# A change to a kernel

A Trainium2 kernel in Tile for eight cores. Each change is traced through the code before it is run; then its result is given, and at the end why.

## The inputs

From the reference program:

~~~python
kernel_name = 'mk_conv_seq_d2_conv_nchw384_93e2cc'
def setup_float32(seed: int = 0):
    np.random.seed(seed)
    _w = jnp.asarray
    def _rec_inputs():
        import jax
        import jax.numpy as jnp
        _gk = jax.random.key(0)
        x = 7.572e-06 + 1 * jax.random.normal(jax.random.fold_in(_gk, 1), (32, 384, 28, 28), jnp.float32)
        return x
    x = _rec_inputs()
    def _L0_conv_setup():
        import jax, jax.numpy as jnp
        import numpy as np
        C = 384
        H = 4 * C
        EPS_LN = 1e-06
        EPS_GRN = 1e-06
        key = jax.random.key(0)
        ks = jax.random.split(key, 8)
        x = jax.random.normal(ks[0], (32, C, 28, 28), dtype=jnp.float32)
        dw_w = jax.random.normal(ks[1], (C, 1, 7, 7), dtype=jnp.float32) * 0.02
        dw_b = jnp.zeros((C,), dtype=jnp.float32)
        ln_g = jnp.ones((C,), dtype=jnp.float32)
        ln_b = jnp.zeros((C,), dtype=jnp.float32)
        w1 = jax.random.normal(ks[2], (C, H), dtype=jnp.float32) * 0.02
        b1 = jnp.zeros((H,), dtype=jnp.float32)
        grn_g = jnp.zeros((H,), dtype=jnp.float32)
        grn_b = jnp.zeros((H,), dtype=jnp.float32)
        w2 = jax.random.normal(ks[3], (H, C), dtype=jnp.float32) * 0.02
        b2 = jnp.zeros((C,), dtype=jnp.float32)
        return {'x': x, 'dw_w': dw_w, 'dw_b': dw_b, 'ln_g': ln_g, 'ln_b': ln_b, 'w1': w1, 'b1': b1, 'grn_g': grn_g, 'grn_b': grn_b, 'w2': w2, 'b2': b2}
    _L0_conv_all = _L0_conv_setup()
    _L0_conv_in = {k: v for k, v in _L0_conv_all.items() if k in ('dw_w', 'dw_b', 'ln_g', 'ln_b', 'w1', 'b1', 'grn_g', 'grn_b', 'w2', 'b2', )}
    del _L0_conv_all
    def _L1_conv_setup():
        import jax, jax.numpy as jnp
        import numpy as np
        B, C, H, W_SP = (32, 384, 64, 64)
        R = 8
        STD = 0.02
        key = jax.random.key(0)
        ks = jax.random.split(key, 6)
        return {'x': jax.random.normal(ks[0], (B, C, H, W_SP), dtype=jnp.float32), 'W1': jax.random.normal(ks[1], (R, C), dtype=jnp.float32) * STD, 'W2_1': jax.random.normal(ks[2], (R, C // R), dtype=jnp.float32) * STD, 'W2_2': jax.random.normal(ks[3], (R,), dtype=jnp.float32) * STD, 'W3': jax.random.normal(ks[4], (R, C), dtype=jnp.float32) * STD, 'Wfc': jax.random.normal(ks[5], (C, 3 * R), dtype=jnp.float32) * STD}
    _L1_conv_all = _L1_conv_setup()
    _L1_conv_in = {k: v for k, v in _L1_conv_all.items() if k in ('W1', 'W2_1', 'W2_2', 'W3', 'Wfc', )}
    del _L1_conv_all
    return {
        "x": x,
        "L0_conv_dw_w": _L0_conv_in["dw_w"],
        "L0_conv_dw_b": _L0_conv_in["dw_b"],
        "L0_conv_ln_g": _L0_conv_in["ln_g"],
        "L0_conv_ln_b": _L0_conv_in["ln_b"],
        "L0_conv_w1": _L0_conv_in["w1"],
        "L0_conv_b1": _L0_conv_in["b1"],
        "L0_conv_grn_g": _L0_conv_in["grn_g"],
        "L0_conv_grn_b": _L0_conv_in["grn_b"],
        "L0_conv_w2": _L0_conv_in["w2"],
        "L0_conv_b2": _L0_conv_in["b2"],
        "L1_conv_W1": _L1_conv_in["W1"],
        "L1_conv_W2_1": _L1_conv_in["W2_1"],
        "L1_conv_W2_2": _L1_conv_in["W2_2"],
        "L1_conv_W3": _L1_conv_in["W3"],
        "L1_conv_Wfc": _L1_conv_in["Wfc"],
    }
def setup_inputs():
    return {k: jnp.asarray(v).astype(jnp.bfloat16) for k, v in setup_float32(0).items()}
~~~

## The kernel

This version passes the check below.

~~~python
from concourse import mybir, bass, masks
from concourse.libnrt import PhysicalAddress, get_dma_mask_from_physical, logical_to_physical_core_id
BF = mybir.dt.bfloat16
F32 = mybir.dt.float32
U32 = mybir.dt.uint32
ET = mybir.EngineType
ACT = mybir.ActivationFunctionType
ALU = mybir.AluOpType
AX = mybir.AxisListType
G8 = [list(range(8))]
def input_shard_spec():
    a = ("core_a", "core_b", "hbm")
    return {"L0_conv_dw_w": (a, None, None, None), "L0_conv_dw_b": (a,)}
def kernel(tc, ins, outs):
    nc = tc.nc
    x, out = ins["x"], outs[0]
    xf = x[:, :, :, :].rearrange("n c h w -> n c (h w)")
    of = out[:, :, :, :].rearrange("n c h w -> n c (h w)")
    pid_s = nc.sync.partition_id()
    T0 = logical_to_physical_core_id(0, 0)
    MASK = [0] + [get_dma_mask_from_physical(logical_to_physical_core_id(r, 0), T0) for r in range(1, 8)]
    with (
        tc.sbuf_pool(name="per", bufs=1) as per,
        tc.tile_pool(name="dr", bufs=1, space=bass.MemoryType.DRAM) as dr,
        tc.sbuf_pool(name="lnp", bufs=2) as lnp,
        tc.sbuf_pool(name="lny", bufs=1) as lny,
        tc.psum_pool(name="pmm", bufs=2) as pmm,
        tc.psum_pool(name="pm2", bufs=1) as pm2,
        tc.psum_pool(name="psm", bufs=2) as psm,
        tc.manual_schedule(engines={ET.PE, ET.DVE, ET.Activation, ET.Pool, ET.SP}),
    ):
        vs = dr.tile([48, 640], BF, name="vs")
        yrt = per.tile([128, 10976], BF, name="yrt")
        yr = [yrt[:, 2688 * k:2688 * k + 2688].rearrange("p (r b c) -> p r b c", r=8, b=7) for k in range(4)]
        xrt = per.tile([128, 4, 3, 784], BF, name="xrt")
        xres = [xrt[:, k, :, :] for k in range(4)]
        ident = per.tile([128, 128], BF, name="ident")
        sel = per.tile([128, 112], BF, name="sel")
        neghalf = per.tile([128, 7], F32, name="neghalf")
        warm = per.tile([128, 1], F32, name="warm")
        half = per.tile([128, 12], F32, name="half")
        ones = per.tile([128, 128], F32, name="ones")
        w1 = per.tile([128, 3, 1536], BF, name="w1")
        w2 = per.tile([128, 12, 384], BF, name="w2")
        b2t = per.tile([128, 5], F32, name="b2t")
        prm = per.tile([128, 45], F32, name="prm")
        gbb = per.tile([128, 12], BF, name="gbb")
        b1, gg = prm[:, 0:12], prm[:, 12:24]
        big = [0]
        def bank2():
            big[0] = (big[0] + 1) % 3
            if big[0]:
                return pmm.tile([128, 2, 512], F32, name="pm", tag="mm")
            return pm2.tile([128, 2, 512], F32, name="pn", tag="m2")
        lng, lnb, b2 = prm[:, 36:39], prm[:, 39:42], prm[:, 42:45]
        aT = per.tile([128, 3, 3, 8], BF, name="aT")
        fc = per.tile([128, 3, 24], BF, name="fc")
        fcT = per.tile([8, 3, 384], BF, name="fcT")
        scl = per.tile([8, 3], F32, name="scl")
        w22 = per.tile([8, 1], BF, name="w22")
        pv = per.tile([48, 128], BF, name="pv")
        aW = per.tile([8, 3, 384], BF, name="aW")
        w21 = per.tile([8, 48], BF, name="w21")
        def ln_stats(k):
            st = lnp.tile([128, 7, 6], F32, name="st")
            mv = lnp.tile([128, 7, 2], F32, name="mv")
            rs = lnp.tile([128, 7], F32, name="rs")
            for b in range(7):
                nc.vector.bn_stats(out=st[:, b, :], in_=yr[k][:, :, b, :])
                yield
            for b in range(7):
                nc.vector.bn_aggr(out=mv[:, b, :], in_=st[:, b, :])
            nc.vector.tensor_scalar_add(rs[:], mv[:, :, 1], 1e-6)
            nc.gpsimd.tensor_tensor(out=rs[:, 0:4], in0=rs[:, 0:4], in1=neghalf[:, 0:4], op=ALU.pow)
            nc.gpsimd.tensor_tensor(out=rs[:, 4:7], in0=rs[:, 4:7], in1=neghalf[:, 4:7], op=ALU.pow)
            yield mv, rs
        def ln_norm(k, mv, rs):
            yn = lny.tile([128, 7, 8, 48], BF, name="yn")
            for b in range(7):
                nc.vector.tensor_scalar(out=yn[:, b, :, :], in0=yr[k][:, :, b, :], scalar1=mv[:, b, 0:1], scalar2=rs[:, b:b + 1],
                                        op0=ALU.subtract, op1=ALU.mult)
            return yn
        def ln_t(yn, ynT, i, dve, pt=None):
            ynf = yn[:].rearrange("p b r c -> p b (r c)")
            (b0, nb_), j = ((0, 4), (4, 3))[i // 3], i % 3
            if pt is None:
                pt = psm.tile([128, 448], F32, name="pt2", tag="s")
            for b in range(nb_):
                nc.tensor.matmul(pt[:, 112 * b:112 * b + 112], ynf[:, b0 + b, 128 * j:128 * j + 128], sel[:], start=True, stop=True)
            o, i_ = ynT[:, j, 112 * b0:112 * (b0 + nb_)], pt[:, 0:112 * nb_]
            if dve:
                nc.vector.tensor_scalar(out=o, in0=i_, scalar1=lng[:, j:j + 1], scalar2=lnb[:, j:j + 1], op0=ALU.mult, op1=ALU.add)
            else:
                nc.scalar.activation(out=o, in_=i_, func=ACT.Identity, bias=lnb[:, j:j + 1], scale=lng[:, j:j + 1])
        early = tc.sbuf_pool(name="early", bufs=1)
        with early as ea, tc.collective(replica_groups=G8, shared_outs=yr, sems=3, stream="x") as cx:
            dw = ea.tile([48, 7, 7], BF, name="dw")
            dwb = ea.tile([48, 1], BF, name="dwb")
            vt = ea.tile([48, 640], BF, name="vt")
            xr = [ea.tile([96, 4, 784], BF, name=f"xr{k}") for k in range(4)]
            TG = (16, 16, 16)
            T = [ea.tile([113, n, 384], BF, name=f"T{i}") for i, n in enumerate(TG)]
            TC = [(T[i], c) for i, n in enumerate(TG) for c in range(n)]
            xTf = [ea.tile([113, 336 * n], BF, name=f"xT{i}") for i, n in enumerate((8, 8, 8, 8))]
            xT = [v[:].rearrange("p (c n b) -> p c n b", c=48, b=7) for v in xTf]
            ys = [ea.tile([128, n, 7, 48], BF, name=f"y{i}") for i, n in enumerate((8, 8, 8, 8))]
            junk = ea.tile([128, 512], BF, name="junk")
            one = ea.tile([128, 1], BF, name="one")
            v0 = vs[:]
            def load_x(k, n2, eng, pid):
                eng.dma_start(out=xr[k][48 * n2:48 * n2 + 48, :, :],
                              in_=xf[8 * k + n2:8 * k + 8:2, bass.ds(pid * 48, 48), :].rearrange("m c f -> c m f"))
            def load_T(i, hi, eng):
                c0 = sum(TG[:i])
                src = bass.AP(v0.tensor, v0.offset + c0 * 640 + 128, [[1, 28], [640, TG[i]], [1, 256]])
                eng.dma_start(out=T[i][28 * hi:28 * hi + 28, :, 128 - 32 * hi:384 - 32 * hi], in_=src)
            def load_Tb(i, eng):
                c0 = sum(TG[:i])
                eng.dma_start(out=T[i][112:113, :, 128:256], in_=vs[c0:c0 + TG[i], 512:640].unsqueeze(0))
            def clear_T(i, eng):
                for e0, e1 in ((0, 128), (288, 384)):
                    eng.memset(T[i][0:112, :, :].bitcast(F32)[:, :, e0 // 2:e1 // 2], 0.0)
            nc.sync.dma_start(out=dw[:], in_=ins["L0_conv_dw_w"][:, 0, :, :])
            nc.scalar.dma_start(out=dwb[:], in_=ins["L0_conv_dw_b"][:].unsqueeze(1))
            nc.vector.memset(warm[:], 0.0)
            nc.vector.memset(one[:], 1.0)
            nc.vector.memset(junk[:].bitcast(F32), 0.0)
            nc.vector.memset(vt[:, 0:512].bitcast(F32), 0.0)
            clear_T(0, nc.vector)
            nc.vector.tensor_copy(vt[:, 156:156 + 224].rearrange("p (i j) -> p i j", j=32)[:, :, 0:7], dw[:])
            nc.vector.tensor_copy(vt[:, 512:640], dwb[:].to_broadcast([48, 128]))
            clear_T(1, nc.vector)
            nc.vector.memset(xTf[0][96:113, :].bitcast(U32), 0x3F803F80)
            masks.make_identity(nc, ident[:])
            clear_T(2, nc.gpsimd)
            nc.scalar.activation(out=warm[:], in_=warm[:], func=ACT.Gelu)
            def spin(n):
                p = bank2()
                for _ in range(n):
                    nc.tensor.matmul(p[:, 0, :], junk[:, 0:128], junk[:], start=True, stop=True)
            load_x(0, 0, nc.sync, pid_s)
            nc.scalar.copy(xTf[1][96:113, :], one[96:113, :].to_broadcast([17, 2688]))
            nc.sync.dma_start(out=vs[:], in_=vt[:])
            load_x(0, 1, nc.sync, pid_s)
            load_x(1, 0, nc.sync, pid_s)
            load_x(1, 1, nc.sync, pid_s)
            for i in range(3):
                for hi in range(4):
                    load_T(i, hi, nc.sync)
            for k in range(2, 4):
                load_x(k, 0, nc.sync, pid_s)
                load_x(k, 1, nc.sync, pid_s)
            r0 = 0
            for nm, n in (("b1", 12), ("grn_g", 12), ("grn_b", 12), ("ln_g", 3), ("ln_b", 3), ("b2", 3)):
                nc.gpsimd.dma_start(out=pv[r0:r0 + n, :], in_=ins["L0_conv_" + nm][:].rearrange("(j p) -> j p", p=128))
                r0 += n
            for i in range(3):
                load_Tb(i, nc.gpsimd)
            nc.gpsimd.memset(sel[:], 1.0)
            nc.gpsimd.affine_select(out=sel[:].rearrange("p (a b) -> p a b", a=4), in_=sel[:].rearrange("p (a b) -> p a b", a=4),
                                    pattern=[[32, 4], [1, 28]], compare_op=ALU.is_equal, fill=0.0, base=-127, channel_multiplier=1)
            nc.gpsimd.memset(neghalf[:], -0.5)
            nc.gpsimd.memset(half[:], 0.5)
            nc.gpsimd.memset(b2t[:], 0.0)
            nc.gpsimd.memset(ones[:], 1.0)
            nc.gpsimd.memset(scl[:], 1.0)
            nc.gpsimd.dma_start(out=fc[:], in_=ins["L1_conv_Wfc"][:, :].rearrange("(j p) r -> p j r", p=128))
            nc.gpsimd.dma_start(out=aW[:, 0, :], in_=ins["L1_conv_W1"][:, :])
            nc.gpsimd.dma_start(out=aW[:, 2, :], in_=ins["L1_conv_W3"][:, :])
            nc.gpsimd.dma_start(out=w21[:], in_=ins["L1_conv_W2_1"][:, :])
            nc.gpsimd.dma_start(out=w22[:], in_=ins["L1_conv_W2_2"][:].unsqueeze(1))
            def xpose(k, m):
                if m % 2:
                    pt = psm.tile([128, 512], F32, name="px", tag="s")[0:112, :]
                else:
                    pt = bank2()[0:112, 0, :]
                pt = pt.bitcast(BF)[:, 0:672].rearrange("p (b c) -> p b c", b=7)
                for b in range(7):
                    nc.tensor.transpose(pt[:, b, :], xr[k][:, m, 112 * b:112 * b + 112], ident[0:96, 0:96])
                o = xT[k][0:112, :, 2 * m:2 * m + 2, :]
                o, i_ = o.rearrange("p c n b -> p n c b"), pt.rearrange("p b (n c) -> p n c b", n=2)
                if m % 2 == 0 and k < 3:
                    nc.vector.tensor_copy(o, i_)
                else:
                    nc.scalar.copy(o, i_)
            def conv(o, c, i):
                Tc, cc = TC[c]
                xc = xT[i][:, c, :, :]
                nc.tensor.matmul(o, Tc[:, cc, 128:256], xc, start=True, stop=False)
                nc.tensor.matmul(o[:, :, 0:6], Tc[0:112, cc, 256:384], xc[0:112, :, 1:7], start=False, stop=False)
                nc.tensor.matmul(o[:, :, 1:7], Tc[0:112, cc, 0:128], xc[0:112, :, 0:6], start=False, stop=True)
            def convp(i, c0):
                split = i < 2 and c0 == 32
                pc = None if split else bank2()
                for g in range(2):
                    pg = psm.tile([128, 512], F32, name="pc", tag="s")[:, 0:448] if split else pc[:, g, 0:448]
                    c1 = c0 + 8 * g
                    for ci in range(8):
                        conv(pg[:, 56 * ci:56 * ci + 56].rearrange("p (n b) -> p n b", b=7), c1 + ci, i)
                    o, i_ = ys[i][:, :, :, c1:c1 + 8].rearrange("p n b c -> p c (n b)"), pg.rearrange("p (c m) -> p c m", c=8)
                    if i == 1:
                        nc.vector.tensor_copy(o, i_)
                    else:
                        nc.scalar.copy(o, i_)
            def exch(k, src, sem):
                return cx.remote_dma_broadcast_einops(yr[k].rearrange("p r b c -> p r (b c)"), src.rearrange("p s b c -> p s (b c)"),
                                                      remote_sem=sem, rearrange="R p S e -> S p R e")
            def prep(i):
                if i == 0:
                    pp = psm.tile([128, 45], BF, name="pp", tag="s")
                    nc.tensor.transpose(pp[:], pv[0:45, :], ident[0:45, 0:45])
                    nc.vector.tensor_copy(prm[:], pp[:])
                    nc.vector.tensor_copy(gbb[:], pp[:, 24:36])
                elif i == 4:
                    pa = psm.tile([128, 3, 3, 8], BF, name="pa", tag="s")
                    for s in range(3):
                        for j in range(3):
                            nc.tensor.transpose(pa[:, s, j, :], aW[:, s, 128 * j:128 * j + 128], ident[0:8, 0:8])
                    nc.vector.tensor_copy(aT[:], pa[:])
                else:
                    s = i - 1
                    pf = psm.tile([8, 3, 128], BF, name="pf", tag="s")
                    for j in range(3):
                        nc.tensor.transpose(pf[:, j, :], fc[:, j, 8 * s:8 * s + 8], ident[:])
                    nc.vector.tensor_copy(fcT[:, s, :].rearrange("p (j c) -> p j c", j=3), pf[:])
            spin(11)
            for k in range(2):
                for m in range(4):
                    xpose(k, m)
            spin(3)
            am = aW[:, 1, :].rearrange("p (r g) -> p r g", g=48)
            nc.gpsimd.tensor_copy(am, w21[:].unsqueeze(1).to_broadcast([8, 8, 48]))
            nc.gpsimd.affine_select(out=am, in_=am, pattern=[[-1, 8], [0, 48]], compare_op=ALU.is_equal, fill=0.0, base=0, channel_multiplier=1)
            nc.gpsimd.tensor_copy(scl[:, 1:2], w22[:])
            for i in range(2, 4):
                nc.gpsimd.memset(xTf[i][96:113, :].bitcast(U32), 0x3F803F80)
            for c0 in range(0, 32, 16):
                convp(0, c0)
                convp(1, c0)
            prep(0)
            convp(0, 32)
            n0 = exch(0, ys[0][:], cx.sems[0])
            convp(1, 32)
            n1 = exch(1, ys[1][:], cx.sems[1])
            pid_g = nc.gpsimd.partition_id()
            nc.gpsimd.dma_start(out=w1[:], in_=ins["L0_conv_w1"][:, :].rearrange("(j p) f -> p j f", p=128))
            nc.gpsimd.dma_start(out=w2[:], in_=ins["L0_conv_w2"][:, :].rearrange("(j p) f -> p j f", p=128))
            for k in range(4):
                nc.gpsimd.dma_start(out=xres[k], in_=xf[bass.ds(pid_g + 8 * k, 1), :, :].rearrange("n (j c) f -> c (n j) f", j=3))
            for k, m in ((2, 0), (2, 1), (2, 2), (2, 3), (3, 0), (3, 1)):
                xpose(k, m)
            convp(2, 0)
            xpose(3, 2)
            xpose(3, 3)
            cx.wait_inc(cx.sems[0], n0, acquire=[yr[0]])
            r = list(ln_stats(0))[-1]
            cx.wait_inc(cx.sems[1], n1, acquire=[yr[1]])
            st1 = ln_stats(1)
            for _ in range(3):
                next(st1)
            yn = ln_norm(0, *r)
            yT = lnp.tile([128, 3, 784], BF, name="ynT")
            convp(2, 16)
            convp(2, 32)
            n2 = exch(2, ys[2][:], cx.sems[2])
            convp(3, 0)
            convp(3, 16)
            ln_t(yn, yT, 0, True)
            ln_t(yn, yT, 1, True)
            convp(3, 32)
            for i in range(2, 6):
                ln_t(yn, yT, i, i % 2 == 0, bank2()[:, 0, :] if i > 3 else None)
            n2 += exch(3, ys[3][:], cx.sems[2])
            cx.wait_inc(cx.sems[2], n2, acquire=[yr[2], yr[3]])
        with (
            tc.sbuf_pool(name="late", bufs=2, reuse_waits="tile") as la,
            tc.sbuf_pool(name="gp", bufs=9, reuse_waits="tile") as gp,
            tc.sbuf_pool(name="zp", bufs=5, reuse_waits="tile") as zp,
            tc.sbuf_pool(name="land", bufs=1, reuse_waits="tile") as lp,
        ):
            lda = [lp.tile([128, 7, 784], BF, name=f"ld{j}")[:] for j in range(3)]
            ldb = [yrt[:, 0:5488], yrt[:, 5488:10976], xrt[:, 0:3, :, :].rearrange("p k j f -> p (k j f)")[:, 0:5488]]
            ldb = [v.rearrange("p (n f) -> p n f", n=7) for v in ldb]
            ja = lp.tile([128, 784], BF, name="ja")
            jd = lp.tile([128, 784], BF, name="jd")
            LAG = (3, 3, 5, 5)
            SQA = ((1, 3, 5, 8), (2, 3, 4, 6, 7, 8), (2, 3, 4, 6, 7, 8), (2, 3, 4, 6, 10))
            G = [[None] * 4 for _ in range(4)]
            ss = [None] * 4
            w2s = [None] * 4
            z = [[None] * 3 for _ in range(4)]
            stt = [None] * 4
            pm = [None]
            pend = []
            mid = {}
            PX = ((0, 400), (400, 656), (656, 784))
            zsteps = set()
            def mlp1(k, f, ynT):
                if f == 0:
                    ss[k] = la.tile([128, 12], F32, name="ss")
                if f % 3 == 0:
                    G[k][f // 3] = gp.tile([128, 3, 784], BF, name="G")
                g = G[k][f // 3][:, f % 3, :]
                p = bank2() if k == 0 else pmm.tile([128, 2, 512], F32, name="pm", tag="mm")
                for h, j in [(h, j) for h in range(2) for j in range(3)] if (k, f) == (0, 0) else [(h, j) for j in range(3) for h in range(2)]:
                    nc.tensor.matmul(p[:, h, 0:392], w1[:, j, 128 * f:128 * f + 128], ynT[:, j, 392 * h:392 * h + 392],
                                     start=(j == 0), stop=(j == 2))
                nc.scalar.activation(out=g.rearrange("p (h q) -> p h q", h=2), in_=p[:, :, 0:392], func=ACT.Gelu, bias=b1[:, f:f + 1], scale=1.0)
                if f in SQA[k]:
                    nc.scalar.activation(out=ja[:], in_=g, func=ACT.Square, accum_out=ss[k][:, f:f + 1])
                else:
                    pend.append(lambda: nc.vector.tensor_tensor_reduce(out=jd[:], in0=g, in1=g, scale=1.0, scalar=0.0, op0=ALU.mult, op1=ALU.add,
                                                                       accum_out=ss[k][:, f:f + 1]))
            def grn_pow(k, gx, f0, f1):
                if 0 not in gx:
                    gx[0] = la.tile([128, 12], F32, name="gx")
                nc.gpsimd.tensor_tensor(out=gx[0][:, f0:f1], in0=ss[k][:, f0:f1], in1=half[:, f0:f1], op=ALU.pow)
            def grn(k, gx):
                pg = psm.tile([128, 12], F32, name="pg", tag="s")
                nc.tensor.matmul(pg[:], ones[:], gx[:], start=True, stop=True)
                mg = la.tile([128, 1], F32, name="mg")
                nc.vector.tensor_reduce(out=mg[:], in_=pg[:], axis=AX.X, op=ALU.add)
                nc.vector.tensor_scalar(out=mg[:], in0=mg[:], scalar1=1.0 / 1536, scalar2=1e-6, op0=ALU.mult, op1=ALU.add)
                nc.vector.reciprocal(mg[:], mg[:])
                sc = la.tile([128, 12], F32, name="sc")
                nc.vector.scalar_tensor_tensor(out=sc[:], in0=gx[:], scalar=mg[:], in1=gg, op0=ALU.mult, op1=ALU.mult)
                nc.vector.tensor_scalar_add(sc[:], sc[:], 1.0)
                w2s[k] = la.tile([128, 12, 384], BF, name="w2s")
                def scale(f0, f1):
                    for f in range(f0, f1):
                        nc.vector.tensor_scalar(out=w2s[k][:, f, :], in0=w2[:, f, :], scalar1=sc[:, f:f + 1], scalar2=None, op0=ALU.mult)
                scale(0, 9 if k == 3 else 12)
                if k == 3:
                    at(12 * 4 + 6, lambda: scale(9, 12))
            def p2(k, j):
                if (k, j) in ((2, 2), (3, 1), (3, 2)):
                    return pmm.tile([128, 2, 512], F32, name="pm", tag="mm")
                return pm2.tile([128, 2, 512], F32, name="pn", tag="m2")
            def mlp2(k, c):
                j, q = c // 4, c % 4
                if c == 0:
                    stt[k] = la.tile([128, 3, 5], F32, name="stt")
                if q == 0:
                    pm[0] = p2(k, j)
                p = pm[0]
                if (k, j) == (3, 2):
                    if q > 1:
                        pm[0] = p2(3, 3 - q) if q == 3 else p2(3, 1)
                    a, b = PX[max(q - 1, 0)]
                    for f in (range(6 * q, 6 * q + 6) if q < 2 else range(12)):
                        nc.tensor.matmul(pm[0][:, 0, 0:b - a], w2s[k][:, f, 128 * j:128 * j + 128], G[k][f // 3][:, f % 3, a:b],
                                         start=(f == 0), stop=(f == 11))
                    return
                for i, (f, h) in enumerate([(f, h) for f in range(3 * q, 3 * q + 3) for h in range(2)]):
                    if (k, c, i) in mid:
                        mid[k, c, i]()
                    nc.tensor.matmul(p[:, h, 0:392], w2s[k][:, f, 128 * j:128 * j + 128], G[k][f // 3][:, f % 3, 392 * h:392 * h + 392],
                                     start=(f == 0), stop=(f == 11))
            def stat_dve(k, j):
                z[k][j] = zp.tile([128, 784], F32, name="z")
                zj = z[k][j][:]
                if (k, j) != (3, 2):
                    nc.vector.tensor_tensor_reduce(out=zj.rearrange("p (h q) -> p h q", h=2), in0=pm[0][:, :, 0:392],
                                                   in1=xres[k][:, j, :].rearrange("p (h q) -> p h q", h=2), scale=1.0,
                                                   scalar=-3.0e38, op0=ALU.add, op1=ALU.max, accum_out=stt[k][:, 1, j:j + 1])
                    nc.vector.tensor_reduce(out=stt[k][:, 2, j:j + 1], in_=zj, axis=AX.X, op=ALU.min)
            def stat_act(k, j):
                nc.scalar.activation(out=ja[:], in_=z[k][j][:], func=ACT.Copy, scale=1.0 / 784, accum_out=stt[k][:, 0, j:j + 1])
            def stat_px(h):
                a, b = PX[h]
                zh, t = z[3][2][:, a:b], stt[3]
                src, dst = 2 + h, (3, 4, 2)[h]
                nc.vector.tensor_tensor_reduce(out=zh, in0=pm[0][:, 0, 0:b - a], in1=xres[3][:, 2, a:b], scale=1.0,
                                               scalar=t[:, 1, src:src + 1] if h else -3.0e38, op0=ALU.add, op1=ALU.max,
                                               accum_out=t[:, 1, dst:dst + 1])
                nc.scalar.activation(out=ja[:, a:b], in_=zh, func=ACT.Copy, scale=1.0 / 784, accum_out=t[:, 0, dst:dst + 1])
                nc.vector.tensor_scalar(out=jd[:, a:b], in0=zh, scalar1=0.0, scalar2=t[:, 2, src:src + 1] if h else 3.0e38, op0=ALU.add, op1=ALU.min,
                                        accum_out=t[:, 2, dst:dst + 1])
            def gate_a(k):
                sb = la.tile([128, 3, 5], BF, name="sb")
                n = 5 if k == 3 else 3
                nc.vector.tensor_tensor(out=sb[:, :, 0:n], in0=stt[k][:, :, 0:n], in1=b2t[:, 0:n].unsqueeze(1).to_broadcast([128, 3, n]), op=ALU.add)
                pc = psm.tile([128, 8], F32, name="pcm", tag="s")
                for s in range(3):
                    m = n if s == 0 else 3
                    for j in range(m):
                        nc.tensor.matmul(pc[0:8, s:s + 1], aT[:, s, min(j, 2), :], sb[:, s, j:j + 1], start=(j == 0), stop=(j == m - 1))
                cb = la.tile([8, 3], BF, name="cb")
                nc.vector.tensor_tensor(out=cb[:], in0=pc[0:8, 0:3], in1=scl[:], op=ALU.mult)
                return cb
            def gate_b(k, cb):
                pl = psm.tile([128, 8], F32, name="pl", tag="s")
                for j in range(3):
                    for s in range(3):
                        nc.tensor.matmul(pl[:, j:j + 1], fcT[:, s, 128 * j:128 * j + 128], cb[:, s:s + 1], start=(s == 0), stop=(s == 2))
                lg = la.tile([128, 3], F32, name="lg")
                nc.vector.tensor_tensor(out=lg[:], in0=pl[:, 0:3], in1=b2t[:, 0:3], op=ALU.add)
                if k < 2:
                    nc.vector.tensor_scalar(out=lg[:], in0=lg[:], scalar1=0.5, scalar2=None, op0=ALU.mult)
                return lg, [la.tile([128, 784], BF, name=f"o{j}") for j in range(3)]
            def sigm(k, j, lg, o):
                zj = z[k][j][:]
                if k < 2:
                    nc.scalar.activation(out=zj, in_=zj, func=ACT.Tanh, bias=lg[:, j:j + 1], scale=0.5)
                    return
                for a, b in ((0, 392), (392, 784)) if (k, j) == (3, 0) else ((0, 784),):
                    nc.scalar.activation(out=o[j][:, a:b], in_=zj[:, a:b], func=ACT.Sigmoid, bias=lg[:, j:j + 1], scale=1.0)
            def affine(k, j, o):
                nc.vector.tensor_scalar(out=o[j][:], in0=z[k][j][:], scalar1=0.5, scalar2=0.5, op0=ALU.mult, op1=ALU.add)
            def gather(k, o):
                ld = ldb if k == 2 else lda
                ns = (3, 3, 4, 5)[k]
                if k == 3:
                    parts = [(0, 0, 392, 0), (0, 392, 784, 0), (1, 0, 784, 1), (2, 0, 392, 2), (2, 392, 784, 3)]
                else:
                    parts = [(j, 0, 784, j) for j in range(3)]
                with tc.collective(replica_groups=G8, shared_outs=ld, sems=ns, stream=f"g{k % 2}", alternate_barrier_sems=True) as cg:
                    for arm in tc.SwitchCoreId([ET.Pool, ET.SP], n=128):
                        rank = arm.logical % 8
                        base = arm.logical - rank
                        t0 = PhysicalAddress.from_phys(logical_to_physical_core_id(base, 0), node_id=0)
                        mask = get_dma_mask_from_physical(arm.pa.phys, t0.phys)
                        if rank:
                            for j, a, b, sm in parts:
                                cg.remote_dma(ld[j][:, rank - 1, a:b], o[j][:, a:b], remote_sem=cg.sems[ns - 1 if k > 1 and rank == 1 else sm],
                                              pid=t0.pnc, routing_id=t0.rid, dma_engine_mask=mask)
                        else:
                            cg.wait_entry_barrier(synchronizes=ld)
                            for j in range(3):
                                nc.sync.dma_start(out=of[8 * k, 128 * j:128 * j + 128, :], in_=o[j][:])
                            def store(j, r0, r1, a, b):
                                nc.sync.dma_start(out=of[8 * k + r0:8 * k + r1, 128 * j:128 * j + 128, a:b].rearrange("n c f -> c n f"),
                                                  in_=ld[j][:, r0 - 1:r1 - 1, a:b])
                            n = [get_dma_mask_from_physical(logical_to_physical_core_id(base + r, 0), t0.phys).bit_count() for r in range(8)]
                            r0 = 1
                            if k > 1:
                                r0 = 2
                                cg.wait_inc(cg.sems[ns - 1], len(parts) * n[1], acquire=[ld[j][:, 0:1, :] for j in range(3)])
                                for j in range(3):
                                    store(j, 1, 2, 0, 784)
                            for i, (j, a, b, sm) in enumerate(parts):
                                if i + 1 < len(parts) and parts[i + 1][3] == sm:
                                    continue
                                m = sum(p[3] == sm for p in parts)
                                a = 0 if m > 1 else a
                                cg.wait_inc(cg.sems[sm], m * sum(n[r0:8]), acquire=[ld[j][:, r0 - 1:7, a:b]])
                                store(j, r0, 8, a, b)
            hooks = {}
            def at(t, fn):
                hooks.setdefault(t, []).append(fn)
            LN = {}
            def sched_ln(k, t0, n, t1, t2):
                def start():
                    LN[k] = [st1 if k == 1 else ln_stats(k), None, None, None]
                def stat_step():
                    LN[k][1] = next(LN[k][0])
                def norm():
                    LN[k][2] = ln_norm(k, *LN[k][1])
                    LN[k][3] = lnp.tile([128, 3, 784], BF, name="ynT")
                at(t0, start)
                for i in range(5 if k == 1 else 8):
                    at(t0 + i // n, stat_step)
                at(t1, norm)
                for i in range(6):
                    zsteps.add(t2 + i // 2)
                    at(t2 + i // 2, lambda i=i: ln_t(LN[k][2], LN[k][3], i, i % 2 == 0))
            LN[0] = [None, None, None, yT]
            for i, t in ((1, 0), (2, 4), (3, 11), (4, 13)):
                at(t, lambda i=i: prep(i))
            sched_ln(1, 0, 8, 3, 7)
            for k in range(4):
                e = 12 * (k + 1)
                gx = {}
                for f0, f1, t0 in ((0, 6, 7), (6, 9, 10), (9, 11, 11), (11, 12, 11)):
                    at(e - 12 + t0, lambda k=k, gx=gx, f0=f0, f1=f1: grn_pow(k, gx, f0, f1))
                at(e + 1, lambda k=k, gx=gx: grn(k, gx[0]))
                d0 = e + LAG[k]
                for j in range(3):
                    if (k, j) != (3, 2):
                        at(d0 + 4 * j + 3, lambda k=k, j=j: stat_dve(k, j))
                        zsteps.add(d0 + 4 * j + 3)
                        at(d0 + 4 * j + 4, lambda k=k, j=j: stat_act(k, j))
                    else:
                        at(d0 + 4 * j + 1, lambda: (stat_dve(3, 2), stat_px(0)))
                        at(d0 + 4 * j + 2, lambda: stat_px(1))
                        at(d0 + 4 * j + 3, lambda: stat_px(2))
                if k < 2:
                    sched_ln(k + 2, e + 3, 2, e + 7, e + 8)
                g0 = d0 + (13, 13, 13, 12)[k]
                ob = {}
                def ga(k=k, ob=ob):
                    ob[0] = gate_a(k)
                def gb(k=k, ob=ob):
                    ob[1] = gate_b(k, ob[0])
                if k == 2:
                    mid[3, 1, 5] = ga
                    mid[3, 2, 2] = gb
                else:
                    at(g0, ga)
                    at(g0 + (k < 3), gb)
                for j in range(3):
                    at(d0 + (14, 14, 14, 12)[k] + j * (k < 2), lambda k=k, j=j, ob=ob: sigm(k, j, *ob[1]))
                    if k < 2:
                        at(d0 + 15 + j, lambda k=k, j=j, ob=ob: affine(k, j, ob[1][1]))
                at(d0 + (17, 17, 14, 12)[k], lambda k=k, ob=ob: gather(k, ob[1][1]))
            at(12 * 4 + 2, lambda: nc.scalar.activation(out=warm[:], in_=warm[:], func=ACT.Sigmoid))
            for t in range(12 * 5 + LAG[3] + 1):
                if t < 48:
                    mlp1(t // 12, t % 12, LN[t // 12][3][:])
                if t not in zsteps:
                    while pend:
                        pend.pop(0)()
                for k in range(4):
                    if 0 <= t - 12 * (k + 1) - LAG[k] < 12:
                        mlp2(k, t - 12 * (k + 1) - LAG[k])
                if t == 12:
                    pb2 = psm.tile([128, 16], F32, name="pb2", tag="s")
                    for j in range(3):
                        for f in range(12):
                            nc.tensor.matmul(pb2[:, j:j + 1], w2[:, f, 128 * j:128 * j + 128], gbb[:, f:f + 1], start=(f == 0), stop=(f == 11))
                    nc.vector.tensor_tensor(out=b2t[:, 0:3], in0=pb2[:, 0:3], in1=b2, op=ALU.add)
                for fn in hooks.get(t, ()):
                    fn()
                while pend:
                    pend.pop(0)()
~~~

## The check

Each version is built for the chip and then run in the instruction-level simulator with its race detector on. The run must end, and the outputs must be finite and agree with the reference within bounds. A version can fail by a data race, a semaphore race, a deadlock, NaN or inf, wrong values, a read of memory that it has not written, or a refusal by the build. The simulator fills memory that was never written with NaN and refuses most reads of bytes that still belong to an earlier tile. Tile gives a tile its slot at its first write; tiles of one tag take their slots in the order in which the code first writes them, while other ready work may be reordered; a deadlock over slots is found when the kernel is built.

## Change 1, to the kernel above

~~~diff
--- before.py
+++ after.py
@@ -283,7 +283,7 @@
             ldb = [v.rearrange("p (n f) -> p n f", n=7) for v in ldb]
             ja = lp.tile([128, 784], BF, name="ja")
             jd = lp.tile([128, 784], BF, name="jd")
-            LAG = (3, 3, 5, 5)
+            LAG = (4, 4, 5, 5)
             SQA = ((1, 3, 5, 8), (2, 3, 4, 6, 7, 8), (2, 3, 4, 6, 7, 8), (2, 3, 4, 6, 10))
             G = [[None] * 4 for _ in range(4)]
             ss = [None] * 4
~~~

### Trace

1. The diff has one hunk. `LAG` goes from (3, 3, 5, 5) to (4, 4, 5, 5). It moves, for k=0 and k=1, every step computed from `d0 = e + LAG[k]`: `mlp2`, `stat_dve`, `stat_act`, gates, `sigm`, `affine` and `gather`. It also moves the members of `zsteps` that come from `stat_dve`. Touched by timing only, among others: tags G, z, w2s, stt, lg, o*, "m2", "s", streams g0/g1. No shape changes.

2. New times. k=0: e=12, d0=16, `mlp2` at 16..27. k=1: e=24, d0=28, `mlp2` at 28..39. k=2 stays at 41..52 and k=3 at 53..64. The loop is range(66), so step 65 still exists. No two batches overlap, so `pm[0]` is not overwritten: `stat_dve(0, 2)` falls at 27, after `mlp2(0, 11)` at 27 and before `mlp2(1, 0)` at 28.

3. Does G (bufs=9) still find slots? The tenth tile, G[2][1], is first written at t=27. It replaces G[0][0], last read by `mlp2(0, 8)` at t=24. G[3][0] at 36 replaces G[0][3], read last at 27. G[3][1] at 39 replaces G[1][0], read last at 36. Every release precedes the write in program order.

4. z (bufs=5): writes at 19, 23, 27, 31, 35, 39, then 44, 48, 52. The sixth (39) needs z[0][0], last read by `affine` at 31. The ninth (52) needs z[1][0], read last at 43. w2s[2] at 37 needs w2s[0], done at 27; w2s[3] at 49 needs w2s[1], done at 39. stt[2] at 44 needs stt[0], read at 29; stt[3] at 56 needs stt[1], read at 41. All have room.

5. Gates. k=0: `stat_act(0, 2)` at 28, ga 29, gb 30, `sigm` 30..32, `affine` 31..33, `gather` 33. At 30 gb is registered before `sigm`; at 33 `affine` is registered before `gather`. k=1: 40, 41, 42, 42..44, 43..45, 45. Same order holds.

6. Does `gather` on Pool change place against `grn_pow`? k=2 pows fall at 31, 34, 35, 35, with gather 0 moving from 32 to 33. k=3 pows fall at 43, 46, 47, 47, with gather 1 moving from 44 to 45. The Pool order is unchanged. `xres[0]` and `xres[1]` are read by 39, before gather 2 lands over them at 55.

7. `zsteps`. Old members from `stat_dve`: 18, 22, 26, 30, 34, 38. New: 19, 23, 27, 31, 35, 39. The others are 7-9, 20-22, 32-34, and for k=2, 3: 44, 48, 52, 56, 60. What does membership do? `if t not in zsteps:` flushes `pend` before `mlp2` and before the hooks; a member step flushes only in the final `while pend:`, after `for fn in hooks.get(t, ())`.

8. What hook at 23 or 35 reads something pending? `grn_pow` for k=1 has entry (11, 12, 11): `at(e - 12 + t0, ...)` = 24 - 12 + 11 = 23. It reads `ss[k][:, f0:f1]` = ss[1][:, 11:12]. The writer is `mlp1(1, 11)` at t=23. Since 11 is not in SQA[1] = (2, 3, 4, 6, 7, 8), the write is the `tensor_tensor_reduce` lambda in `pend`. As 23 is now in `zsteps`, that lambda is issued only after the hooks. Pool's `pow` is thus traced before any write of column 11.

9. Is the column covered otherwise? `ss[k] = la.tile(...)` has no memset, and other columns are written singly through `accum_out`. Columns 9 and 10 are flushed at 21 and 22, so the (9, 11) call is fine. Column 11 of ss[1] is not written. Dependencies follow program order, so the reader cannot wait for a later writer; the reduce is instead held behind the read.

10. k=2 repeats it: t=35 is a member, 11 is not in SQA[2], and ss[2][:, 11:12] is read early. For k=0 (t=11) and k=3 (t=47) neither step is a member, so the flush comes first. The other pow calls, (0, 6) at 19 and 31 and (6, 9) at 22 and 34, read columns 0 to 5 and 6 to 8, whose writes were issued in earlier steps.

11. How does it show? The `late` pool follows the closed `early` pool, so these bytes are either never written (NaN) or still an earlier tile's. The read itself is of a tile column without a writer, met at `grn_pow(1)` well before any output or gather. The other steps closed. A refused read is the forecast; NaN travelling through `gx` into `w2s[1]` is the second possibility.

Verdict before the run: it reads memory that it has not written, or goes out of bounds (chance of passing: 4 in 100).

### Result

The version read memory that it had not written, or went out of bounds.

~~~text
concourse.bass_interp.WorkerFailure: Worker process crashed during simulation: 2 (exit code 1), 3 (exit code 1), 5 (exit code 1), 6 (exit code 1)
Worker 2 raised RuntimeError: Attempt to read data for sbuf tensor ss_1302 (id: 68) accessed memory that's uninitialized
(The other workers' errors are in this exception's `raised`, and on stderr.)
~~~

## Trying a fix

Steps 8 to 10 of the trace hold: worker 2's uninitialized `ss_1302` is an `ss` tile, likely `ss[1]` at column 11, read at step 23 before its pending reduce. `grn_pow` must drain `pend` first, which also mends step 35.

~~~diff
--- before.py
+++ after.py
@@ -313,4 +313,6 @@
                                                                        accum_out=ss[k][:, f:f + 1]))
             def grn_pow(k, gx, f0, f1):
+                while pend:
+                    pend.pop(0)()
                 if 0 not in gx:
                     gx[0] = la.tile([128, 12], F32, name="gx")
~~~

Every column that a `pow` reads is now issued first, whatever `zsteps` holds, and `LAG` stays (4, 4, 5, 5). At 23 and 35 `stat_dve` is registered earlier, so it still precedes the reduce. No tile, count or byte is added. The slot distances of G, z, `w2s` and `stt` close with room. What remains is a fault hidden behind the first, in the moved gathers or gates, and none was found in the recount. Chance of passing: 93 in 100.

The patched version passed the check.

The run confirms that draining `pend` inside `grn_pow` removes the refused read and that `LAG` = (4, 4, 5, 5) passes the check; the patched version was not run on a chip. The patch cures the fault. Recounted, no Vector instruction changes place: no Vector work is registered behind a `grn_pow` call within its step. Nothing of the change is given up, and step 35 is covered by the same lines.

## Why change 1 failed

The rule is that a read depends only on writes traced before it. `pend` holds back a column's only writer, and what protected column 11 before the change was the early flush at steps 23 and 35, neither of which was then in `zsteps`. The patch ties the flush to the reader, so the order no longer hangs on that set.

A chip would be harmed too (not run): by the failing order Pool raises leftover bytes to a power and the sum of squares arrives late. With the test's zero `grn_g`, a finite result of that power would be multiplied away in `sc`, but NaN (which a negative leftover also gives) would not, and a nonzero `grn_g` would give wrong scales.

The trace in hindsight. The forecast was right. Step 8 decided it, matching the pow at 23 with the deferred reduce, and step 7 supplied the new member 23. Steps 7 to 9, and step 10 on column 11, hold when recounted. Step 4 lists `z` writes only to 52; those at 56, 60 and 62 also find slots, released at 44, 45 and 55. Step 6 leaves out `xres[2]`, whose block j = 0 `ldb[2]` also covers; that block is last read at 44, and the rest of `xres[2]` at 52, before gather 2 at 55. The first result settles step 11's doubt: the read itself was refused, as uninitialized memory, before NaN could travel. The patched version's pass bears out that the other steps moved by `LAG` closed.

To carry over. When a schedule constant also decides which steps flush a deferred-work list early, recompute that set and check, for every hook on a newly added step, that the deferred writer of each column it reads is issued before it.
